# A change to a kernel

A Trainium2 kernel in raw Bass. Each change is traced through the code before it is run; then its result is given, and at the end why.

## The inputs

From the reference program:

~~~python
kernel_name = 'mk_recurrent_d1_jaxref_r8_3ea9d3'
~~~

The reference program's inputs, by name, type and shape:

~~~text
L0_attn_x: float32 [4, 512, 128]
L0_attn_Wq: float32 [8, 128, 128]
L0_attn_Wk: float32 [8, 128, 128]
L0_attn_Wv: float32 [8, 128, 128]
L0_ffn_ln_g: float32 [128]
L0_ffn_ln_b: float32 [128]
L0_ffn_w_qkv: float32 [3072, 128]
L0_ffn_w_lo: float32 [128, 1024]
L0_ffn_rt_q: float32 [2, 128]
L0_ffn_rt_kv: float32 [2, 128]
L0_ffn_qnorm_g: float32 [2, 128]
L0_ffn_cnorm_g: float32 [2, 128]
L0_ffn_null_kv: float32 [2, 2, 16, 1, 64]
L0_ffn_w_q: float32 [2, 1024, 128]
L0_ffn_w_kv: float32 [2, 2048, 128]
L0_ffn_w_out: float32 [2, 128, 1024]
~~~

## The kernel

This version passes the check below. Parts that the changes do not touch are left out, as marked.

~~~python
from contextlib import ExitStack
import numpy as np
import concourse.bass as bass
from concourse import mybir
P = 128
B, N, D = 4, 512, 128
BLK = N // P
NB = B * BLK
HA = 8
DH = 64
H = 16
PAIRS = H // 2
W = 64
NW = N // W
ON_ACT = (3, 4)
WQ = NW - 1
G = 2
NQ, NKV = 32, 128
# ... lines 19 to 22 left out
Q_ROWS = WQ * B * G
Q_AT = 64
# ... lines 25 to 28 left out
SCALE = DH**-0.5
UNITS = 4
# ... lines 31 to 34 left out
AX = mybir.AxisListType
# ... lines 36 to 39 left out
def shape_constants():
# ... lines 41 to 53 left out
    own = late == odd
# ... lines 55 to 73 left out
    c["iota"] = np.tile(np.arange(1, P + 1, dtype=f), (P, 1))
    h4, qq = np.arange(P) // NQ, np.arange(P) % NQ
# ... lines 76 to 79 left out
def build(nc, dram, out):
    ctx = ExitStack()
    with ctx:
        def sb(name, shape, dt=F32):
            return ctx.enter_context(nc.sbuf_tensor(name, shape, dt))
        def sem(name):
            return ctx.enter_context(nc.semaphore(name))
        x = sb("x", [P, NB, D])
        xhat = sb("xhat", [P, NB, D])
# ... lines 89 to 92 left out
        ident = sb("ident", [P, P])
# ... lines 94 to 104 left out
        iota = sb("iota", [P, P])
        own = sb("own", [P, H])
# ... lines 107 to 115 left out
        NK = sb("NK", [P, G, H])
# ... lines 117 to 129 left out
        kvcol = sb("kvcol", [P, 2, 4])
# ... lines 131 to 135 left out
        early = sb("early", [P, EARLY])
        STAGE = 13824
        stage = sb("stage", [P, STAGE])
        def part(region, at, shape):
            size = int(np.prod(shape))
            names = "abcdef"[:len(shape)]
            v = region[:, at:at + size]
            if len(shape) == 1:
                return v, at + size
            spec = f"p ({' '.join(names)}) -> p {' '.join(names)}"
            return v.rearrange(spec, **{n: s for n, s in zip(names, shape)}), at + size
# ... lines 147 to 182 left out
        yT, o = part(stage, o, [2, N])
        vN, o = part(stage, o, [2, BLK, D])
        simA, o = part(stage, o, [2, 3, N])
# ... lines 186 to 188 left out
        pB, o = part(stage, o, [2, NW, P])
        pTB, o = part(stage, o, [NW, P])
        vS, o = part(stage, o, [2, BLK, P])
        vB, o = part(stage, o, [2, BLK, P])
        assert o <= before_routed, o
        o = routed_weights
        rc, o = part(stage, o, [2, 2, N])
        rs, o = part(stage, o, [2, 2, N])
        axB, o = part(stage, STAGE - 2 * N, [2, N])
        rot, o = part(early, 0, [2, 2, N])
        qkT, o = part(early, after_b, [2, 2, 2, N])
# ... lines 200 to 204 left out
        qsel, o = part(early, o, [G, B, 2 * P])
        pC, o = part(early, o, [3, 4, P])
        U, o = part(early, o, [WQ, H, NQ])
        assert o <= dead_in_b - PAIRS * D, o
        OHQ, o = part(early, dead_in_b, [NB, P])
        assert o <= after_b, o
        axC, o = part(early, after_b, [H, WQ, NQ])
# ... lines 212 to 218 stand in the diff
        sN, o = part(stage, o, [2, BLK, D])
        assert o <= routed_weights, o
        o = routed_weights
# ... lines 222 to 233 stand in the diff
        rsC = sb("rsC", [P, 3, 4])
        riC = sb("riC", [P, WQ * 4])
        pnall = sb("pnall", [P, WQ * 4])
        pn16 = sb("pn16", [P, WQ * 4, 4])
        pnT = sb("pnT", [H, WQ * NQ])
        ps = ctx.enter_context(nc.psum_tensor("ps", [P, 8, N], F32))
# ... lines 240 to 259 left out
        w_in = sem("w_in")
# ... lines 261 to 272 left out
        pv_done = sem("pv_done")
        sT_in = sem("sT_in")
        codes = sem("codes")
# ... lines 276 to 282 stand in the diff
        vB_in = sem("vB_in")
        vS_zero = sem("vS_zero")
        vS_in = sem("vS_in")
# ... lines 286 to 293 left out
        loc_in = sem("loc_in")
        code_out = sem("code_out")
        qcode_in = sem("qcode_in")
# ... lines 297 to 303 stand in the diff
        u_dve = sem("u_dve")
        null_out = sem("null_out")
        null_in = sem("null_in")
# ... lines 307 to 333 left out
        def at_least(eng, s, n):
            if not isinstance(n, int) or n > 0:
                eng.wait_ge(s, n)
# ... lines 337 to 351 left out
                   [(1, 0, 2 * P, N)]]
        block = ctx.enter_context(nc.Block())
        J_GA, J_WV, J_XNT, J_XLNT, J_END = 0, 2, 4, 8, 12
# ... lines 355 to 362 stand in the diff
            xv = dram["x"].rearrange("b (k p) d -> p (b k) d", p=P)
            for b in range(B):
                sp.dma_start(x[:, b * BLK:(b + 1) * BLK, :], xv[:, b * BLK:(b + 1) * BLK, :]).then_inc(s_x[b], 16)
            sp.dma_start(aq[:], dram["Wq"].rearrange("h e d -> e h d")).then_inc(s_wa, 16)
            sp.dma_start(ak[:], dram["Wk"].rearrange("h e d -> e h d")).then_inc(s_wa, 16)
            sp.dma_start(ident[:], dram["ident"]).then_inc(s_ident, 16)
            sp.dma_start(bv, dram["bv"]).then_inc(s_wb, 16)
            sp.dma_start(bo, dram["bo"]).then_inc(s_wb, 16)
            sp.dma_start(rtq[:], dram["rt_q"]).then_inc(s_const, 16)
            sp.dma_start(rtk[:], dram["rt_kv"]).then_inc(s_const, 16)
            sp.dma_start(lng[:], dram["ln_g"]).then_inc(s_const, 16)
            sp.dma_start(lnb[:], dram["ln_b"]).then_inc(s_const, 16)
            sp.dma_start(qg[:], dram["qg"]).then_inc(s_const, 16)
            sp.dma_start(cg[:], dram["cg"]).then_inc(s_const, 16)
            sp.dma_start(nkv[:], dram["null"]).then_inc(s_const, 16)
            tiles = [causal, cos, sin, windowf, rmask, rinvk, half, eps, iota, own, fold]
            for name, t in zip(CONSTS[1:], tiles):
                sp.dma_start(t[:], dram[name]).then_inc(s_const, 16)
            sp.dma_start(wvT, dram["WvT"]).then_inc(s_wv, 16)
# ... lines 382 to 399 stand in the diff
                sp.dma_start(ov[:, b * BLK:(b + 1) * BLK, :], res[:, b * BLK:(b + 1) * BLK, :]).then_inc(s_out, 16)
            sp.wait_ge(s_out, 16 * B)
        @block.gpsimd
        def _(pool):
# ... lines 404 to 411 left out
            for w in range(KV_W0, WQ):
                for g in range(G):
                    at = kv_row(w, g, 0)
                    pool.tensor_copy(flat[:, at:at + (B - 1) * (KV_ROWS + 1) + 1:KV_ROWS + 1],
                                     rtk[:, g:g + 1].broadcast_to([P, B]))
            flat = RTq.rearrange("p c r -> p (c r)")
            for w in range(WQ):
                for g in range(G):
                    at = w * B * Q_ROWS + q_row(w, g, 0)
                    last = pool.tensor_copy(flat[:, at:at + (B - 1) * (Q_ROWS + 1) + 1:Q_ROWS + 1],
                                            rtq[:, g:g + 1].broadcast_to([P, B]))
            pool.drain()
            pool.tensor_copy(identb[:], ident[:]).then_inc(s_rt, 1)
            for i, t in enumerate((nkb, nvb)):
                for hf in range(2):
                    rows = slice(hf * DH, (hf + 1) * DH)
                    pool.drain()
                    for g in range(G):
                        flat = t[rows, g].rearrange("p a b -> p (a b)")
                        last = pool.tensor_copy(flat[:, hf::H + 2], nkv[rows, i, g, :])
            last.then_inc(s_null, 1)
# ... lines 433 to 436 left out
            def head(h):
                at_least(pool, y_out, 4 * h)
# ... lines 439 to 442 left out
            for qk in range(2):
                for f in range(2):
                    to = wqk[:, qk, f].rearrange("p j (a h d) -> p (j a) h d", a=2, h=2)
                    t = pool.tensor_scalar(to, wqk_in[:, :, qk, :, f, :], (SCALE, 1.0)[qk], None, ALU.mult)
            t.then_inc(s_wq, 1)
            with pool.Fori(2, HA) as h:
                head(h)
            def add(s):
                k, qk = s % 2, s % 2
# ... lines 452 to 458 stand in the diff
                        to = to.rearrange("p (r i t) -> p i r t", r=2, t=W)
                        a, b = (v.rearrange("p (i r t) -> p i r t", r=2, t=W) for v in (a, b))
                    pool.tensor_tensor(to, a, b, (ALU.subtract, ALU.add)[f]).then_inc(rot_in, 1)
            def shifted(u):
# ... lines 463 to 465 left out
                pool.tensor_copy(vS[0:W, u % 2], vB[0:W, u % 2])
                pool.drain()
                pool.tensor_copy(vS[W:P, u % 2, 1:BLK], vB[W:P, u % 2, 0:BLK - 1]).then_inc(vS_in, 1)
                pool.drain()
            def pick_columns(b):
                if b == 0:
                    pool.wait_ge(qcode_in, 1)
                for j in range(BLK):
                    for g in range(G):
                        r = g * B + b
                        t = pool.tensor_scalar(OHQ[:, b * BLK + j, g * W:(g + 1) * W], iota[:, 0:W],
                                               qcode[:, j, r:r + 1], None, ALU.is_equal)
                t.then_inc(ohq_in, 1)
            add(0)
            pool.drain()
            pool.wait_ge(pv_done, B)
            pool.memset(vS[W:P, :, 0, :], 0.0).then_inc(vS_zero, 1)
            pool.drain()
# ... lines 484 to 494 stand in the diff
            def onehots(g, b, it, k):
                at_least(pool, gx_out, it * 6 + k - 1)
                col = (k + 1 - KV_W0) * G * B + g * B
# ... lines 498 to 519 stand in the diff
                        pool.wait_ge(loc_in, B)
                        pool.memset(oT[:], 0.0).then_inc(oT_zero, 1)
            sequences(pool, sequence)
            for b in range(B):
                pool.wait_ge(y_ready, b + 1)
                pool.wait_ge(ft_in, 3 * b + 3)
                pool.tensor_tensor(sN[:, b % 2].rearrange("p j n -> p (j n)"),
                                   sN[:, b % 2].rearrange("p j n -> p (j n)"),
                                   yN[:, b % 2].rearrange("p j n -> p (j n)"), ALU.mult).then_inc(sy_ready, 1)
        @block.tensor
        def _(pe):
            def bank(i, n=1):
                return ps[:, i] if n == 1 else ps[:, i:i + n]
            def job(k):
                at_least(pe, prep_in, k - 3)
                return bank(4 + k % 4)
            def product(to, j, lhs, rhs):
                for k in range(4):
                    h = 8 * (j // 2) + 2 * k + j % 2
                    rows = slice(DH * (h % 2), DH * (h % 2 + 1))
                    t = pe.matmul(to[:, k * D:(k + 1) * D], lhs[rows, h // 2, :], rhs[rows, h // 2, :],
# ... lines 541 to 543 left out
            for j in range(2):
                to = job(J_GA + j)
                for k in range(4):
                    t = pe.matmul(to[:, k * D:(k + 1) * D], aq[:, 4 * j + k, :], ak[:, 4 * j + k, :],
# ... lines 548 to 551 left out
            for j in range(2):
                to = job(J_WV + j)
# ... lines 554 to 556 left out
            for b in range(B):
                to = job(J_XNT + b)
                pe.wait_ge(s_xn, b + 1)
                for k in range(BLK):
                    t = pe.transpose(to[:, k * P:(k + 1) * P], xn[:, b * BLK + k, :], ident[:])
                t.then_inc(prep_out, 1)
            for b in range(B):
                to = job(J_XLNT + b)
                pe.wait_ge(s_xh2, b + 1)
                for k in range(BLK):
                    t = pe.transpose(to[:, k * P:(k + 1) * P], xh2[:, b * BLK + k, :], ident[:])
# ... lines 568 to 574 left out
            for w in range(WQ):
                for b in range(B):
                    t = pe.matmul(ps[Q_AT:Q_AT + Q_ROWS, 1, 0:W], RTq[:, w * B + b, :],
                                  xnT[:, b, W * (w + 1):W * (w + 2)],
# ... lines 579 to 584 left out
            for b in range(B):
                pe.matmul(bank(b), identb[:], zerob[:], start=True, stop=False)
            def a_y(h, b, jobs=0):
                u = 4 * h + b
# ... lines 589 to 595 stand in the diff
                pe.wait_ge(y_in, u + 1)
                for k in range(BLK):
                    t = pe.matmul(ps[:, 7, k * D:(k + 1) * D], xnT[:, b, k * P:(k + 1) * P],
                                  wvT[:, bass.ds(h, 1), :].rearrange("p o d -> p (o d)"), start=True, stop=True)
                t.then_inc(v_out, 1)
            def a_scores(h, b, s):
# ... lines 602 to 604 left out
                if s == 0:
                    at_least(pe, diag_in, u)
                else:
                    at_least(pe, relu_in, 2 * u + s - 2)
                for m, at, q0, q1 in A_STEPS[s]:
                    t = pe.matmul(ps[:, 4 + s, at:at + q1 - q0], xnT[:, b, m * P:(m + 1) * P],
                                  yT[:, b % 2, q0:q1], start=True, stop=True)
                t.then_inc(sc_out, 1)
            def a_sums(h, b, s):
# ... lines 614 to 619 left out
                for m, at, q0, q1 in A_STEPS[s]:
                    t = pe.matmul(ps[:, b, q0:q1], vN[:, b % 2, m, :], simA[:, b % 2, s, at:at + q1 - q0],
                                  start=False, stop=False, skip_group_check=True)
                return t
            def weights(job, prior):
                pe.wait_ge(v_in, prior)
                at_least(pe, w_in, job)
                if job == 0:
                    pe.wait_ge(s_wc, 64)
                if job == W_NULL:
                    pe.wait_ge(s_null, 1)
                    for g in range(G):
                        for p in range(PAIRS):
                            pe.matmul(ps[:, 7, g * H:(g + 1) * H], cq[:, g * PAIRS + p, :], nkb[:, g, p, :],
                                      start=(p == 0), stop=(p == PAIRS - 1))
                        for p in range(PAIRS):
                            t = pe.matmul(ps[0:H, 7, P * (g + 1):P * (g + 2)], nvb[:, g, p, :],
                                          co[:, g * PAIRS + p, :], start=(p == 0), stop=(p == PAIRS - 1))
                elif job < W_NULL:
                    t = product(bank(7), job, cq, ck)
                else:
                    t = product(bank(7), job - W_W2C, cv, co)
# ... lines 642 to 644 left out
            def b_project(s):
                j, qk = divmod(s, 2)
                b, p = divmod(2 * j, PAIRS)
                if s > 0:
                    pe.wait_ge(roped, s)
                for f in range(2):
                    t = pe.matmul(bank(f), wqk[:, qk, f, p // 2, :], xlnT[:, b, :], start=True, stop=True)
                t.then_inc(qk_out, 1)
            a_y(0, 0)
            a_v(0, 0)
            def head(h, first, last):
                for b in range(UNITS):
# ... lines 657 to 663 stand in the diff
                    elif not first:
                        a_sums(h - 1, UNITS - 1, 2)
                    if last and b > 0:
                        close(b - 1)
                    if not more:
                        pe.wait_ge(s_wq, 1)
                        pe.wait_ge(sT_in, 2)
                        b_project(0)
                    if more:
                        a_y(nh, nb, at if (first or last) and b > 0 else 0 if first else W_NULL + 1)
                    a_scores(h, b, 1)
                    if more and jobs:
                        a_v(nh, nb)
                    a_sums(h, b, 0)
                    if jobs and more:
                        weights(jobs[0], prior=4 * h + b + 2)
# ... lines 680 to 683 left out
                    if jobs and more:
                        weights(jobs[1], prior=4 * h + b + 2)
                    if first and b == UNITS - 1:
                        weights(W_NULL, prior=4 * h + b + 2)
            sweep(pe, HA, head)
            b_project(1)
            a_sums(HA - 1, UNITS - 1, 2)
            close(UNITS - 1)
            def code_columns():
                pe.wait_ge(codes, 1)
                for c in range(4):
                    n = min(P, CTX - c * P)
                    pe.transpose(ps[0:n, 4, c * KV_ROWS:(c + 1) * KV_ROWS], RE[0:KV_ROWS, c * P:c * P + n],
                                 ident[0:KV_ROWS, 0:KV_ROWS])
                rows = slice(Q_AT, Q_AT + Q_ROWS)
                pe.transpose(ps[:, 5, 0:Q_ROWS], qhalf[rows, :], ident[rows, rows]).then_inc(code_out, 1)
            def b_values(u):
                b, p = divmod(u, PAIRS)
# ... lines 702 to 709 left out
            def b_scores(u):
                if u > 0:
                    pe.wait_ge(exp_in, 2 * u)
                for h in range(2):
# ... lines 714 to 720 stand in the diff
                    for h, odd in ((0, 0), (1, 1), (0, 1), (1, 0)):
                        rows = slice(DH * h, DH * (h + 1))
                        w = 2 * i + odd
                        if odd or i == 0:
                            keys = kT[rows, :, i, :]
                        else:
                            keys = flat[rows, W * i:W * (i + 4)].rearrange("p (c t) -> p c t", t=W)[:, 0:4:3, :]
                        to = ps[W * odd:W * (odd + 1), 4 + h, i * P:(i + 1) * P]
                        t = pe.matmul(to.rearrange("p (c t) -> p c t", t=W), qT[rows, W * w:W * (w + 1)], keys,
# ... lines 730 to 732 left out
            def b_turn_probs(u):
                pe.wait_ge(vB_in, min(u + 2, NU))
                if u > 0:
                    pe.wait_ge(pT_in, 2 * u)
                for h in range(2):
                    pe.wait_ge(norm_in, 2 * u + h + 1)
                    for i in range(BLK):
                        t = pe.transpose(ps[:, 2 + h, i * P:(i + 1) * P], pB[:, u % 2, BLK * h + i, :], ident[:])
                    t.then_inc(pT_out, 1)
            def b_mix(u):
# ... lines 743 to 746 left out
                for i in range(BLK):
                    for odd in range(2):
                        w = 2 * i + odd
                        for h in range(2):
                            rows = slice(DH * h, DH * (h + 1))
                            t = pe.matmul(ps[rows, 6, W * w:W * (w + 1)], (vB if odd else vS)[:, u % 2, i, rows],
                                          pTB[:, BLK * h + i, W * odd:W * (odd + 1)], start=True, stop=True)
                            if w == NW - 1:
                                t.then_inc(ax_out, 1)
            def b_out(u):
                b, p = divmod(u, PAIRS)
# ... lines 758 to 761 left out
            def pick_queries(b):
                pe.wait_ge(ohq_in, b + 1)
                if b < 2:
                    pe.wait_ge(roped, NU)
                else:
                    pe.wait_ge(qsel_in, b - 1)
                for j in range(BLK):
                    t = pe.matmul(ps[:, b % 2, j * P:(j + 1) * P], xhat[:, b * BLK + j, :],
# ... lines 770 to 782 stand in the diff
            for u in range(NU):
                b_scores(u)
                if u > 0:
                    b_turn_probs(u - 1)
                if u > 1:
                    b_out(u - 2)
                if u > 0:
# ... lines 790 to 797 stand in the diff
                    pick_queries(at + 1)
            end = NU - 1
            pe.wait_ge(exp_in, 2 * NU)
            def gather(b, it, k):
                at_least(pe, xt_in, it * 6 + k)
                if k > 0:
# ... lines 804 to 813 stand in the diff
                at_least(pe, xn_in, it * 6 + k + 1)
                pe.transpose(ps[:, 4, P:2 * P], XN[:, k, :], ident[:]).then_inc(xt_out, 1)
            def expand(g, b, it, s):
                if s > 1:
                    at_least(pe, (u_act, u_dve)[s % 2], it * 4 + s // 2)
                elif s == 0:
                    at_least(pe, cout_in, it - 1)
                for i in range(2):
                    t = pe.matmul(ps[:, s % 2, i * WQ * NQ:(i + 1) * WQ * NQ], G2[:, g * H + 2 * s + i, :],
# ... lines 823 to 839 stand in the diff
                elif w >= 3:
                    pe.wait_ge(cexp_in, it * WQ + w - 2)
                for hg in range(4):
# ... lines 843 to 846 left out
            def turn_probs(it, w):
                pe.wait_ge(cnorm_in, it * WQ + w + 1)
                at_least(pe, cpT_in, it * WQ + w)
                for hg in range(4):
                    t = pe.transpose(ps[:, 3, hg * P:(hg + 1) * P], pC[:, w % 3, hg, :], ident[:])
                t.then_inc(cpT_out, 1)
            def mix(it, w):
                n = W if w == 0 else P
                pe.wait_ge(cpT_in, it * WQ + w + 1)
                at_least(pe, cax_in, it * WQ + w)
                pe.matmul(ps[:, 2, :], XN[0:n, max(w - 1, 0), :], pTC[0:n, w % 2, :],
                          start=True, stop=True).then_inc(cax_out, 1)
            def null_probs(it):
                pe.wait_ge(pn16_in, it + 1)
                for w in range(WQ):
                    t = pe.matmul(ps[0:H, 1, 256 + w * NQ:256 + (w + 1) * NQ],
# ... lines 863 to 865 left out
            def project(g, it, part):
                if part == 0:
                    pe.wait_ge(cax_in, it * WQ + WQ)
                for h in range(part * H // 2, (part + 1) * H // 2):
                    pe.matmul(ps[:, 0, 0:WQ * NQ], W2C[:, g * H + h, :],
                              axC[:, h].rearrange("p w q -> p (w q)"), start=(h == 0), stop=False)
                if part == 1:
                    pe.wait_ge(pnT_in, it + 1)
                    pe.matmul(ps[:, 0, 0:WQ * NQ], NV[:, g, :], pnT[:], start=False, stop=True).then_inc(cout_out, 1)
            def sequence(g, b, it, before):
                if before:
                    pg, _, pit = before
# ... lines 878 to 883 stand in the diff
                    turn_probs(pit, 5)
                else:
                    b_turn_probs(end)
                turn(it, 0)
                expand(g, b, it, 2)
                if before:
                    mix(pit, 4)
                expand(g, b, it, 3)
                if before:
# ... lines 893 to 898 left out
                if before:
# ... lines 900 to 903 left out
                expand(g, b, it, 7)
                if before:
                    mix(pit, 6)
# ... lines 907 to 913 stand in the diff
                if before:
                    project(pg, pit, 0)
                else:
# ... lines 917 to 923 stand in the diff
                    project(pg, pit, 1)
                for w in range(WQ - 3):
                    if w + 3 <= 5:
# ... lines 927 to 933 left out
            def turn_back(b, early=True, late=True):
                at_least(pe, ft_in, 3 * b)
                if early:
                    for j in range(BLK):
                        to = slice(j * P, (j + 1) * P)
                        t = pe.transpose(ps[:, 4, to], OHQ[:, b * BLK + j, :], ident[:])
                    t.then_inc(ft_out, 1)
                    for j in range(BLK):
                        to = slice(j * P, (j + 1) * P)
                        t = pe.transpose(ps[:, 7, to], sT[:, b, to], ident[:])
                    t.then_inc(ft_out, 1)
                if late:
                    for j in range(BLK):
                        to = slice(j * P, (j + 1) * P)
                        t = pe.transpose(ps[:, 6, to], oT[:, b, j].rearrange("p g s -> p (g s)"), ident[:])
                    t.then_inc(ft_out, 1)
            def spread(b):
                pe.wait_ge(ft_in, 3 * b + 3)
                at_least(pe, y_ready, b)
                for j in range(BLK):
                    to = slice(j * P, (j + 1) * P)
                    pe.matmul(ps[:, 5, to], OHS[:, b % 2, j, :], oN[:, b % 2, j, :], start=True, stop=False)
                    t = pe.matmul(ps[:, 5, to], loc[:, b, to], ident[:], start=False, stop=True)
# ... lines 957 to 977 left out
        def _(act):
# ... lines 979 to 983 left out
            def job(k):
# ... lines 985 to 990 left out
            def by_half(to, j):
                at = 8 * (j // 2) + j % 2
# ... lines 993 to 1000 left out
            for b in range(B):
                act.activation(xnT[:, b, :], job(J_XNT + b), ACT.Copy).then_inc(prep_in, 1)
            for b in range(B):
                act.activation(xlnT[:, b, :], job(J_XLNT + b), ACT.Identity, bias=lnb[:, 0:1],
                               scale=lng[:, 0:1]).then_inc(prep_in, 1)
            act.activation(cgs[:], cg[:], ACT.Copy, scale=SCALE)
            act.wait_ge(r_start, 1)
            def descend(i, first=False):
                if not first:
                    act.wait_ge(r_u, i)
                act.activation(RE[:], rmask[:] if first else RU[:], ACT.Exp, scale=eps[:, 0, bass.ds(i, 1)],
# ... lines 1012 to 1022 left out
            def weights(job):
                act.wait_ge(w_out, job + 1)
                blocks = ps[:, 7, :].rearrange("p (a b) -> p a b", b=D)
                if job == W_NULL:
                    for g in range(G):
                        act.activation(NK[:, g, :], ps[:, 7, g * H:(g + 1) * H], ACT.Copy, scale=qg[:, g:g + 1])
                    t = act.activation(NV[:], ps[0:H, 7, P:P * (1 + G)].rearrange("p (g d) -> p g d", g=G), ACT.Copy)
                else:
                    to, gain, j = (G2, qg, job) if job < W_NULL else (W2C, cg, job - W_W2C)
                    g = j * G // 8
                    t = act.activation(by_half(to, j), blocks, ACT.Copy, scale=gain[:, g:g + 1])
                t.then_inc(w_in, 1)
            a_y(0, 0)
            def head(h, first=False, last=False, steps=False, jobs=None):
# ... lines 1037 to 1043 stand in the diff
                    a_relu(h, b, 2)
                    if steps:
                        descend(4 * h + b, first=(first and b == 0))
                    if busy:
                        weights(jobs + 2 * b + 1)
                if jobs == 0:
                    weights(W_NULL)
            head(0, first=True, steps=True, jobs=0)
# ... lines 1052 to 1055 left out
            head(HA - 1, last=True, jobs=W_W2C)
            def b_exp(u, h):
# ... lines 1058 to 1060 left out
                for i in range(BLK):
                    at = BLK * h + i
                    t = act.activation(pB[:, u % 2, at, :], ps[:, 4 + h, i * P:(i + 1) * P], ACT.Exp,
                                       bias=nmB[:, u % 2, at:at + 1], accum_out=rsB[:, u % 2, at:at + 1])
# ... lines 1065 to 1076 left out
                act.wait_ge(vB_out, u + 1)
                act.activation(vB[:, u % 2], ps[:, 2, :].rearrange("p (k d) -> p k d", d=P), ACT.Copy).then_inc(vB_in, 1)
            def b_local(b):
                act.wait_ge(out_done, PAIRS * (b + 1))
# ... lines 1081 to 1087 stand in the diff
                    b_probs(u - 1)
                b_exp(u, 0)
                b_exp(u, 1)
                if u > 0:
                    b_mixed(u - 1)
                if u + 1 < NU:
# ... lines 1094 to 1096 left out
            end = NU - 1
# ... lines 1098 to 1103 left out
            def expanded(g, it, s):
                act.wait_ge(u_out, it * 8 + s + 1)
                act.activation(U[:, :, 2 * s:2 * s + 2, :].rearrange("p w h q -> p h w q"),
                               ps[:, 0, 0:2 * WQ * NQ].rearrange("p (h w q) -> p h w q", h=2, q=NQ),
                               ACT.Copy, scale=cgs[:, g:g + 1]).then_inc(u_act, 1)
            def probs(it, w):
                n, k = (W if w == 0 else P), w % 3
# ... lines 1111 to 1115 left out
            def probs_turned(it, w):
                n = W if w == 0 else P
                act.wait_ge(cpT_out, it * WQ + w + 1)
                at_least(act, cax_out, it * WQ + w - 1)
# ... lines 1120 to 1204 left out
        def _(dve):
# ... lines 1206 to 1223 left out
            dve.tensor_scalar(var3[:, 0, :], mv[:, :, 1], 1e-5, None, ALU.add).then_inc(s_var, 1)
# ... lines 1225 to 1236 left out
            dve.tensor_scalar(var3[:, 2, :], tmp3[:, 0, :], 1e-24 / D, 2.0**40, ALU.max, ALU.mult).then_inc(s_var, 1)
# ... lines 1238 to 1268 left out
            def pick(rows, n):
# ... lines 1270 to 1276 left out
            def a_diag(h, b):
                dve.wait_ge(sc_out, 3 * (4 * h + b) + 1)
                blocks = lambda t: t.rearrange("p (m n) -> p m n", n=P)
                dve.scalar_tensor_tensor(out=blocks(simA[:, b % 2, 0, :]), in0=blocks(ps[:, 4, :]), scalar=0.0,
                                         in1=causal[:].unsqueeze(1).broadcast_to([P, BLK, P]),
                                         op0=ALU.max, op1=ALU.mult).then_inc(diag_in, 1)
# ... lines 1283 to 1302 left out
            def sums(b):
                dve.wait_ge(pv_done, b + 1)
                dve.tensor_tensor(sT[:, b, :], ps[:, b, :], xnT[:, b, :], ALU.add).then_inc(sT_in, 1)
            PICK_UNITS = (HA - 1 - STEP_HEADS) * UNITS
            assert NKV // 8 == 2 * PICK_UNITS
            def head(h, first=False, steps=False, picks=False, last=False):
                for b in range(UNITS):
                    a_diag(h, b)
                    if picks:
                        pick(slice(0, KV_ROWS), CTX)
                    if not (last and b == UNITS - 1):
                        a_v(*((h, b + 1) if b < UNITS - 1 else (h + 1, 0)))
                    if steps and not (first and b == 0):
                        descend(4 * h + b)
                    if picks:
                        pick(slice(0, KV_ROWS), CTX)
                        if b % (UNITS * PICK_UNITS // (NQ // 8) // UNITS) == 0:
                            pick(qrows, W)
                    if last:
# ... lines 1322 to 1325 left out
            head(0, first=True, steps=True)
# ... lines 1327 to 1331 left out
            head(HA - 1, last=True)
            def b_rope(s):
                k = s % 2
                dve.wait_ge(qk_out, s + 1)
                if s >= 2:
                    dve.wait_ge(rot_in, 2 * (s - 1))
                for to, table in ((rc, cos), (rs, sin)):
                    t = dve.tensor_tensor(to[:, k], ps[:, 0:2], table[:].unsqueeze(1).broadcast_to([P, 2, N]), ALU.mult)
                t.then_inc(roped, 1)
            dve.wait_ge(w_in, W_NULL + 1)
# ... lines 1342 to 1347 stand in the diff
            dve.tensor_copy(kvcode[:, 0:3, :], ps[:, 4, 0:3 * KV_ROWS].rearrange("p (c r) -> p c r", c=3))
            dve.tensor_copy(kvcode[0:W, 3, :], ps[0:W, 4, 3 * KV_ROWS:4 * KV_ROWS])
            dve.tensor_copy(qrow_t[:], ps[:, 5, 0:Q_ROWS])
# ... lines 1351 to 1354 left out
            dve.tensor_tensor(qcode[:, 1:, :], odd_even[:, :, 0, :], odd_even[:, :, 1, :], ALU.add)
# ... lines 1356 to 1358 left out
            dve.tensor_tensor(rcnt[:], rcount[:, :, 0:B], rcount[:, :, B:], ALU.add)
            dve.drain()
            dve.tensor_scalar(rcnt[:], rcnt[:], 1.0, 2.0, ALU.add, ALU.mult)
            dve.drain()
            dve.reciprocal(rcnt[:], rcnt[:])
            def b_max(u):
                for h in range(2):
                    dve.wait_ge(sim_out[h], 2 * (u + 1))
                    dve.tensor_reduce(nmB[:, u % 2, BLK * h:BLK * (h + 1)], ps[:, 4 + h].rearrange("p (i n) -> p i n", n=P),
                                      AX.X, ALU.max, negate=True).then_inc(max_in, 1)
            def b_norm(u, h):
                at = slice(BLK * h, BLK * (h + 1))
                dve.wait_ge(exp_in, 2 * u + h + 1)
                dve.reciprocal(riB[:, at], rsB[:, u % 2, at])
                dve.drain()
                dve.tensor_tensor(pB[:, u % 2, at], pB[:, u % 2, at],
# ... lines 1375 to 1390 stand in the diff
                    picked(at + 1)
            dve.memset(pC[:, 0], 0.0)
            def expanded(g, it, s):
                dve.wait_ge(u_out, it * 8 + s + 1)
# ... lines 1395 to 1415 stand in the diff
                dve.tensor_tensor(nm, nm, null, ALU.min)
                dve.drain()
                dve.tensor_tensor(dnC[:, k, :], nm, null, ALU.subtract).then_inc(cmax_in, 1)
            def norms(it, w):
                n, k = (W if w == 0 else P), w % 3
                dve.wait_ge(cexp_in, it * WQ + w + 1)
                at = slice(4 * w, 4 * w + 4)
                dve.tensor_tensor(riC[:, at], rsC[:, k, :], pnC[:, at], ALU.add)
                dve.drain()
                dve.reciprocal(riC[:, at], riC[:, at])
                dve.drain()
                dve.tensor_tensor(pC[:, k, :, 0:n], pC[:, k, :, 0:n],
                                  riC[:, at].unsqueeze(2).broadcast_to([P, 4, n]), ALU.mult).then_inc(cnorm_in, 1)
            def probs_turned(it, w):
                n = W if w == 0 else P
                dve.wait_ge(cpT_out, it * WQ + w + 1)
                at_least(dve, cax_out, it * WQ + w - 1)
                dve.tensor_copy(pTC[0:n, w % 2, :], ps[0:n, 3, :]).then_inc(cpT_in, 1)
            def spread_null(it):
                dve.drain()
                dve.tensor_tensor(pnall[:], pnC[:], riC[:], ALU.mult)
                dve.drain()
                at_least(dve, pnT_out, it)
                dve.tensor_tensor(pn16[:], pnall[:].unsqueeze(2).broadcast_to([P, WQ * 4, 4]),
                                  own[:, 0:4].unsqueeze(1).broadcast_to([P, WQ * 4, 4]),
                                  ALU.mult).then_inc(pn16_in, 1)
            def null_turned(it):
                dve.wait_ge(pnT_out, it + 1)
                dve.tensor_copy(pnT[:], ps[0:H, 1, 256:256 + WQ * NQ]).then_inc(pnT_in, 1)
            def sequence(g, b, it, before):
                expanded(g, it, 1)
                if before:
                    pit = before[2]
                    norms(pit, 6)
                    probs_turned(pit, 5)
                expanded(g, it, 3)
                if before:
# ... lines 1453 to 1470 stand in the diff
            sequences(dve, sequence)
            it = LAST[2]
            norms(it, 6)
            probs_turned(it, 5)
            spread_null(it)
            probs_turned(it, 6)
            def mean(b):
                dve.wait_ge(fin_out, b + 1)
                at_least(dve, sy_ready, b - 1)
                dve.tensor_tensor(yN[:, b % 2], ps[:, 5, :].rearrange("p (j n) -> p j n", j=BLK),
                                  rcnt[:, :, b:b + 1].broadcast_to([P, BLK, D]), ALU.mult).then_inc(y_ready, 1)
            mean(0)
            null_turned(it)
            for b in range(B):
# ... lines 1485 to 1487 left out
                dve.scalar_tensor_tensor(out=eN[:, k], in0=eN[:, k], scalar=1.0, in1=sN[:, k], op0=ALU.add, op1=ALU.mult)
# ... lines 1489 to 1491 left out
                dve.tensor_tensor(res[:, b * BLK:(b + 1) * BLK, :], eN[:, k], x[:, b * BLK:(b + 1) * BLK, :],
                                  ALU.add).then_inc(res_in, 1)
                if b + 2 == B:
                    mean(b + 1)
def kernel(L0_attn_x, L0_attn_Wq, L0_attn_Wk, L0_attn_Wv, L0_ffn_ln_g, L0_ffn_ln_b, L0_ffn_w_qkv, L0_ffn_w_lo,
# ... lines 1497 to 1501 left out
    inner = H * DH
    qkv = a(L0_ffn_w_qkv)
    rows = lambda w: w.reshape(PAIRS, P, D).transpose(1, 0, 2)
    grouped = lambda w: w.reshape(G * PAIRS, P, D).transpose(1, 0, 2)
    kv, null = a(L0_ffn_w_kv), a(L0_ffn_null_kv)
# ... lines 1507 to 1527 left out
~~~

## The check

Each version is built for the chip and then run in the instruction-level simulator with its race detector on. The run must end, and the outputs must be finite and agree with the reference within bounds. A version can fail by a data race, a semaphore race, a deadlock, NaN or inf, wrong values, a read of memory that it has not written, or a refusal by the build. The simulator fills memory that was never written with NaN and refuses most reads of bytes that still belong to an earlier tile.

## Change 1, to the kernel above

~~~diff
--- before.py
+++ after.py
@@ -212,7 +212,6 @@
         pTC, o = part(early, o, [2, 4 * P])
         assert o <= EARLY, o
         o = 0
-        ntmp, o = part(stage, o, [WQ, H])
         oT, o = part(stage, o, [B, BLK, G, W])
         OHS, o = part(stage, o, [2, BLK, P])
         oN, o = part(stage, o, [2, BLK, D])
@@ -222,12 +221,11 @@
         XN, o = part(stage, o, [6, D])
         XT, o = part(stage, o, [2, P])
         OH, o = part(stage, o, [2, 4, P])
-        qrep, o = part(stage, o, [WQ, 4, NQ])
         yN, o = part(stage, o, [2, BLK, D])
         eN, o = part(stage, o, [2, BLK, D])
         res, o = part(stage, o, [NB, D])
         assert o <= STAGE, o
-        nsC = sb("nsC", [P, WQ * 4])
+        nsC = sb("nsC", [P, G, B, WQ + 1, 4])
         nmC = sb("nmC", [P, 3, 4])
         dnC = sb("dnC", [P, 3, 4])
         pnC = sb("pnC", [P, WQ * 4])
@@ -276,7 +274,7 @@
         qk_out = sem("qk_out")
         roped = sem("roped")
         rot_in = sem("rot_in")
-        qk_placed = [sem("q_placed"), sem("k_placed")]
+        qk_placed = [[sem("q_placed_a"), sem("q_placed_b")], [sem("k_placed_a"), sem("k_placed_b")]]
         s_wq = sem("s_wq")
         sim_out = [sem("sim_a"), sem("sim_b")]
         vB_out = sem("vB_out")
@@ -297,7 +295,6 @@
         ohq_in = sem("ohq_in")
         qsel_out = sem("qsel_out")
         qsel_in = sem("qsel_in")
-        rep_in = sem("rep_in")
         oT_zero = sem("oT_zero")
         u_out = sem("u_out")
         u_act = sem("u_act")
@@ -355,8 +352,9 @@
         STEP_HEADS = NITER // UNITS
         NU = B * PAIRS
         NG = NU // 2
-        PLACED = 2 * 2 * 2 * 16
-        LATE = 2 * UNITS
+        PLACED = 2 * 2 * 16
+        W2C_LATE = 8
+        W2C_IN_A = 8 - W2C_LATE
         W_NULL, W_W2C = 2 * UNITS, 2 * UNITS + 1
         @block.sync
         def _(sp):
@@ -382,18 +380,19 @@
             for t, name in ((cq, "cq"), (ck, "ck"), (cv, "cv"), (co, "co")):
                 sp.dma_start(t, dram[name]).then_inc(s_wc, 16)
             sp.dma_start(wqk_in.rearrange("p a k h f d -> p a (k h f d)"), dram["wqk"]).then_inc(s_wqk, 16)
-            for s in range(NU):
-                j, qk = divmod(s, 2)
+            def place(j, qk, a):
+                sp.wait_ge(rot_in, 2 * (2 * j + qk + 1))
+                for f in range(2):
+                    for h in range(2):
+                        at, to = W * a + DH // 2 * h, DH * h + DH // 2 * f
+                        sp.dma_start(qkT[to:to + DH // 2, j % 2, qk, a, :],
+                                     rot[at:at + DH // 2, qk, f, :]).then_inc(qk_placed[qk][a], 16)
+            for j in range(NG):
                 if j >= 2:
                     for h in range(2):
                         sp.wait_ge(sim_out[h], 4 * (j - 1))
-                for f in range(2):
-                    sp.wait_ge(rot_in, 2 * s + f + 1)
-                    for a in range(2):
-                        for h in range(2):
-                            at, to = W * a + DH // 2 * h, DH * h + DH // 2 * f
-                            sp.dma_start(qkT[to:to + DH // 2, j % 2, qk, a, :],
-                                         rot[at:at + DH // 2, s % 2, f, :]).then_inc(qk_placed[qk], 16)
+                for qk, a in ((0, 0), (1, 0), (0, 1), (1, 1)) if j == 0 else ((0, 0), (0, 1), (1, 0), (1, 1)):
+                    place(j, qk, a)
             ov = out.rearrange("b (k p) d -> p (b k) d", p=P)
             for b in range(B):
                 sp.wait_ge(res_in, b + 1)
@@ -452,7 +451,8 @@
                 pool.wait_ge(sT_in, 2 if s == 0 else B)
                 pool.wait_ge(roped, s + 1)
                 if s >= 2:
-                    pool.wait_ge(qk_placed[qk], PLACED * (s // 2))
+                    for a in range(2):
+                        pool.wait_ge(qk_placed[qk][a], PLACED * (s // 2))
                 for f in range(2):
                     to, a, b = rot[:, k, f, :], rc[:, k, f, :], rs[:, k, 1 - f, :]
                     if qk == 1:
@@ -484,11 +484,12 @@
             add(1)
             shifted(0)
             add(2)
+            add(3)
             for u in range(NU):
                 if u + 1 < NU:
                     shifted(u + 1)
-                if u + 3 < NU:
-                    add(u + 3)
+                if u + 4 < NU:
+                    add(u + 4)
                 if u < B:
                     pick_columns(u)
             pool.wait_ge(qsel_in, B)
@@ -498,22 +499,12 @@
                 pool.tensor_copy(kvcol[:, k % 2, :].unsqueeze(2), kvcode[:, :, bass.ds(b + col, 1)])
                 pool.drain()
                 for c in range((k + 3) // 2):
-                    rows = min(P, W * (k + 2) - c * P)
-                    if rows < P:
-                        pool.drain()
-                    t = pool.tensor_scalar(OH[0:rows, k % 2, c, :], iota[0:rows, :], kvcol[0:rows, k % 2, c:c + 1],
+                    t = pool.tensor_scalar(OH[:, k % 2, c, :], iota[:], kvcol[:, k % 2, c:c + 1],
                                            None, ALU.is_equal)
                 t.then_inc(oh_in, 1)
-                if rows < P:
-                    pool.drain()
             def sequence(g, b, it, before):
                 onehots(g, b, it, 1)
                 onehots(g, b, it, 2)
-                at_least(pool, null_out, it)
-                src = qsel[:, g, bass.ds(b, 1), NQ:].rearrange("p o (w q) -> p (o w) q", q=NQ)
-                for r in range(4):
-                    c = pool.tensor_copy(qrep[:, :, r, :], src)
-                c.then_inc(rep_in, 1)
                 for k in range(3, 6):
                     onehots(g, b, it, k)
                     if k == 3 and not before:
@@ -589,7 +580,7 @@
                 pe.wait_ge(g_loaded, h + 1)
                 at_least(pe, v_in, u)
                 if jobs:
-                    pe.wait_ge(w_in, min(jobs, W_W2C + LATE // 2))
+                    pe.wait_ge(w_in, min(jobs, W_W2C + W2C_IN_A))
                 pe.matmul(bank(7), gscr[:], xnT[:, b, :], start=True, stop=True).then_inc(y_out, 1)
             def a_v(h, b):
                 u = 4 * h + b
@@ -657,7 +648,7 @@
                     nh, nb = (h, b + 1) if b < UNITS - 1 else (h + 1, 0)
                     more = not (last and b == UNITS - 1)
                     at = 2 * b + (0 if first else W_W2C)
-                    jobs = (at, at + 1) if first or (last and b < LATE // 4) else ()
+                    jobs = (at, at + 1) if first or (last and 2 * b < W2C_IN_A) else ()
                     a_scores(h, b, 0)
                     if b > 0:
                         a_sums(h, b - 1, 2)
@@ -714,7 +705,7 @@
                     pe.matmul(bank(4 + h), identb[:], windowb[:], start=True, stop=True)
                 j, a = divmod(u, 2)
                 for qk in range(2):
-                    pe.wait_ge(qk_placed[qk], PLACED * (j + 1))
+                    pe.wait_ge(qk_placed[qk][a], PLACED * (j + 1))
                 qT, flat = qkT[:, j % 2, 0, a, :], qkT[:, j % 2, 1, a, :]
                 kT = flat.rearrange("p (r i t) -> p r i t", r=2, t=W)
                 for i in range(BLK):
@@ -770,13 +761,16 @@
                                   OHQ[:, b * BLK + j, :], start=True, stop=True)
                 t.then_inc(qsel_out, 1)
             def late_weights(n):
-                for job in range(W_W2C + LATE // 2 + n, W_W2C + LATE // 2 + n + 2):
+                for job in range(W_W2C + W2C_IN_A + n, W_W2C + W2C_IN_A + n + 2):
                     weights(job, prior=UNITS * HA)
             b_values(0)
+            code_columns()
             late_weights(0)
-            code_columns()
             b_project(2)
             late_weights(2)
+            b_project(3)
+            late_weights(4)
+            late_weights(6)
             pe.wait_ge(qcode_in, 1)
             pe.wait_ge(w_in, W_W2C + 8)
             pe.wait_ge(vS_zero, 1)
@@ -790,8 +784,8 @@
                     b_mix(u - 1)
                 if u + 1 < NU:
                     b_values(u + 1)
-                if u + 3 < NU:
-                    b_project(u + 3)
+                if u + 4 < NU:
+                    b_project(u + 4)
                 elif u + 2 >= NU:
                     at = 2 * (u + 2 - NU)
                     pick_queries(at)
@@ -804,10 +798,9 @@
                     at_least(pe, oh_in, it * 5 + k)
                 n = 1 if k == 0 else (k + 3) // 2
                 for c in range(n):
-                    rows = P if k == 0 else min(P, W * (k + 2) - c * P)
-                    onehot = ident[:] if k == 0 else OH[0:rows, k % 2, c, :]
+                    onehot = ident[:] if k == 0 else OH[:, k % 2, c, :]
                     t = pe.matmul(ps[:, 4, 0:D], onehot,
-                                  xhat[0:rows, bass.ds(b * BLK + c, 1), :].rearrange("p o d -> p (o d)"),
+                                  xhat[:, bass.ds(b * BLK + c, 1), :].rearrange("p o d -> p (o d)"),
                                   start=(c == 0), stop=(c == n - 1))
                 t.then_inc(gx_out, 1)
             def turn(it, k):
@@ -823,17 +816,20 @@
                                   qsel[:, g, bass.ds(b, 1), NQ:].rearrange("p o n -> p (o n)"),
                                   start=True, stop=True)
                 t.then_inc(u_out, 1)
-            def nulls(g, it):
-                at_least(pe, rep_in, it + 1)
-                pe.wait_ge(u_dve, it * 4 + 4)
-                for w in range(WQ):
-                    t = pe.matmul(ps[:, 1, w * H:(w + 1) * H], qrep[:, w].rearrange("p r q -> p (r q)"),
-                                  NK[:, g, :], start=True, stop=True)
+            def nulls():
+                for g in range(G):
+                    for b in range(B):
+                        for hf in range(2):
+                            n = min(P, (WQ - 4 * hf) * NQ)
+                            at = (g * B * 2 + b * 2 + hf) * H
+                            t = pe.matmul(ps[0:n, 5, at:at + H], qsel[:, g, b, NQ + hf * P:NQ + hf * P + n], NK[:, g, :],
+                                          start=True, stop=True)
                 t.then_inc(null_out, 1)
             def scores(it, w):
                 k, n = max(w - 1, 0), (W if w == 0 else P)
                 pe.wait_ge(xt_in, it * 6 + k + 1)
                 if w == 0:
+                    pe.wait_ge(null_in, 1)
                     pe.wait_ge(u_act, it * 4 + 4)
                     pe.wait_ge(u_dve, it * 4 + 4)
                     at_least(pe, cexp_in, it * WQ)
@@ -878,6 +874,7 @@
                 gather(b, it, 0)
                 if not before:
                     pe.wait_ge(qsel_in, B)
+                    nulls()
                 expand(g, b, it, 0)
                 expand(g, b, it, 1)
                 if before:
@@ -907,7 +904,6 @@
                 else:
                     b_out(end)
                 gather(b, it, 2)
-                nulls(g, it)
                 scores(it, 0)
                 scores(it, 1)
                 turn(it, 2)
@@ -917,7 +913,6 @@
                     pe.wait_ge(loc_in, B)
                 scores(it, 2)
                 if before:
-                    pe.wait_ge(null_in, it + 1)
                     null_probs(pit)
                 turn_probs(it, 0)
                 if before:
@@ -1037,7 +1032,7 @@
                 for b in range(UNITS):
                     if not (last and b == UNITS - 1):
                         a_y(*((h, b + 1) if b < UNITS - 1 else (h + 1, 0)))
-                    busy = jobs is not None and not (last and b >= LATE // 4)
+                    busy = jobs is not None and not (last and 2 * b >= W2C_IN_A)
                     a_relu(h, b, 1)
                     if busy:
                         weights(jobs + 2 * b)
@@ -1081,7 +1076,7 @@
                 act.activation(loc[:, b, :], ps[:, 7, :], ACT.Copy).then_inc(loc_in, 1)
             act.preload_act_table_set("exp_and_others")
             b_valued(0)
-            for job in range(W_W2C + LATE // 2, W_W2C + LATE):
+            for job in range(W_W2C + W2C_IN_A, W_W2C + 8):
                 weights(job)
             for u in range(NU):
                 if u > 0:
@@ -1342,6 +1337,7 @@
             b_rope(0)
             b_rope(1)
             sums(UNITS - 1)
+            b_rope(2)
             dve.wait_ge(code_out, 1)
             dve.memset(kvcode[:, 3], 0.0)
             dve.drain()
@@ -1375,16 +1371,18 @@
                                   riB[:, at].unsqueeze(2).broadcast_to([P, BLK, P]), ALU.mult).then_inc(norm_in, 1)
             dve.wait_ge(pv_done, B)
             def picked(b):
+                if b == 0:
+                    dve.wait_ge(qk_placed[1][1], PLACED * NG)
                 dve.wait_ge(qsel_out, b + 1)
                 dve.tensor_copy(qsel[:, :, b, :].rearrange("p g (j s) -> p g j s", s=W),
                                 ps[:, b % 2, :].rearrange("p (j g s) -> p g j s", g=G, s=W)).then_inc(qsel_in, 1)
-            b_rope(2)
+            b_rope(3)
             for u in range(NU):
                 b_max(u)
                 b_norm(u, 0)
                 b_norm(u, 1)
-                if u + 3 < NU:
-                    b_rope(u + 3)
+                if u + 4 < NU:
+                    b_rope(u + 4)
                 elif u + 2 >= NU:
                     at = 2 * (u + 2 - NU)
                     picked(at)
@@ -1395,21 +1393,22 @@
                 dve.tensor_scalar(U[:, :, 2 * s:2 * s + 2, :].rearrange("p w h q -> p h w q"),
                                   ps[:, 1, 0:2 * WQ * NQ].rearrange("p (h w q) -> p h w q", h=2, q=NQ),
                                   cgs[:, g:g + 1], None, ALU.mult).then_inc(u_dve, 1)
-            def null_logits(it):
-                dve.wait_ge(null_out, it + 1)
-                dve.tensor_tensor(ntmp, ps[:, 1, 0:WQ * H].rearrange("p (w h) -> p w h", h=H),
-                                  own[:].unsqueeze(1).broadcast_to([P, WQ, H]), ALU.mult)
-                dve.drain()
-                dve.tensor_reduce(nsC[:], ntmp.rearrange("p w (a b) -> p (w a) b", b=4), AX.X, ALU.add,
-                                  negate=True)
-                dve.drain()
-                dve.tensor_scalar(nsC[:], nsC[:], SCALE, None, ALU.mult).then_inc(null_in, 1)
-                dve.drain()
-            def maxima(it, w):
+            def null_logits():
+                dve.wait_ge(null_out, 1)
+                for wi in range(4):
+                    for h4 in range(4):
+                        pick = 1 if wi < WQ - 4 else 2
+                        got = ps[NQ * wi:NQ * (wi + 1), 5, 0:2 * P].rearrange("p (m a b) -> p m a b", a=4, b=4)
+                        to = nsC[NQ * h4:NQ * (h4 + 1)].rearrange("p g b (f w) a -> p (g b f) w a", f=2)
+                        t = dve.tensor_scalar(to[:, 0:2 * G * B:pick, wi, :], got[:, 0:2 * G * B:pick, :, h4], -SCALE,
+                                              None, ALU.mult)
+                t.then_inc(null_in, 1)
+                dve.drain()
+            def maxima(g, b, it, w):
                 n, k = (W if w == 0 else P), w % 3
                 dve.wait_ge(csim_out, it * WQ + w + 1)
                 nm = nmC[:, k, :]
-                null = nsC[:, 4 * w:4 * w + 4]
+                null = nsC[:, g, bass.ds(b, 1), w, :].rearrange("p o a -> p (o a)")
                 dve.tensor_reduce(nm, ps[:, 5 + k, :].rearrange("p (h n) -> p h n", n=P)[:, :, 0:n], AX.X,
                                   ALU.max, negate=True)
                 dve.drain()
@@ -1453,18 +1452,19 @@
                     probs_turned(pit, 6)
                     spread_null(pit)
                 expanded(g, it, 5)
+                if not before:
+                    null_logits()
                 expanded(g, it, 7)
-                null_logits(it)
-                maxima(it, 0)
-                maxima(it, 1)
+                maxima(g, b, it, 0)
+                maxima(g, b, it, 1)
                 norms(it, 0)
-                maxima(it, 2)
+                maxima(g, b, it, 2)
                 if before:
                     null_turned(pit)
                 norms(it, 1)
                 probs_turned(it, 0)
                 for w in range(WQ - 3):
-                    maxima(it, w + 3)
+                    maxima(g, b, it, w + 3)
                     norms(it, w + 2)
                     if w + 1 not in ON_ACT:
                         probs_turned(it, w + 1)
~~~

### Trace

1. Hunks in order.
 - Stage layout: `ntmp` and `qrep` go; later stage parts shift down; `nsC` becomes [P, G, B, WQ+1, 4] (2·4·8·4 = 256 fp32, 1 KiB).
 - `qk_placed` becomes four semaphores [qk][a]; `PLACED` becomes 64; `rep_in` goes; `LATE` becomes `W2C_LATE = 8`, so `W2C_IN_A = 0`.
 - sync: `place(j, qk, a)` waits both halves of `rot_in`, with a special order at j == 0.
 - Pool: `add` waits two semaphores; `add(3)` in the prologue, then `add(u+4)`; one-hots over full rows; `qrep` copies removed.
 - PE: W2C jobs all late; `code_columns` before `late_weights(0)`; `b_project(3)`; `nulls()` once into bank 5; `scores` waits `null_in`.
 - ACT: `busy` and the late job range.
 - DVE: `b_rope(2)` earlier, `b_rope(3)`; `picked` waits `qk_placed[1][1]`; `null_logits()` once; `maxima` takes g and b.

2. Placement counts. WQ = 7, NU = 4·8 = 32, NG = 16. `place` issues f×h = 4 DMAs of 16, so 64 on `qk_placed[qk][a]`; `PLACED = 2*2*16 = 64`. `b_scores(u)` waits for `PLACED*(j+1)` on its own a. Could group j+1's DMAs fill group j's count? Group j+1 reads `rot` at s = 2(j+1)+qk, and `add(s)` waits both a's at `PLACED*(s//2)` = 64(j+1). Pool's `rot_in` for s is therefore after group j is complete, and `place` waits for `rot_in` 2(2j+qk+1). So every increment of group j precedes the next group's on that semaphore.

3. Order at j == 0: (0,0),(1,0),(0,1),(1,1). (1,0) waits `rot_in` ≥ 4, which needs `add(1)`, and `add(1)` has no placement wait. `add(2)` waits [0][0] and [0][1] at 64; [0][1] follows (1,0), which needs only `add(1)`. Pool's order is add(0), vS memset, add(1), shifted(0), add(2), add(3). `shifted(0)` waits on left-out lines, presumably `vB_in`. No cycle through sync. For j ≥ 2 sync waits `sim_out[h]` 4(j-1): two per unit, so units up to 2(j-1)-1 scored, which frees buffer j%2, last used by j-2 (units 2j-4, 2j-3, count 4(j-1)). Matching.

4. Is a lead of four deadlock-free? At Pool u=0: shifted(1), add(4), pick_columns(0). `add(4)` needs `roped` 5 and placement of s=2 (64·2 on qk 0). Placement j=1 needs `rot_in` 6 and 8, from add(2), add(3). add(3) needs placement j=0 of qk 1. DVE: b_rope(3) before the loop, then b_max(0), norms, b_rope(4). b_rope(s) waits `qk_out` s+1 and `rot_in` 2(s-1). b_rope(3) needs `rot_in` 4, from add(1); b_rope(4) needs 6, from add(2). PE: b_project(2) waits `roped` 2, b_project(3) waits `roped` 3, available from the moved b_rope(2).

5. b_rope(2) now precedes `dve.wait_ge(code_out, 1)`. It waits `qk_out` 3 from `b_project(2)` and `rot_in` 2 from `add(0)`. PE before b_project(2): b_values(0), code_columns, late_weights(0). code_columns waits `codes`, which DVE produces somewhere left out but after pick in A-phase; passing code already ran it before b_project(2). late_weights(0) waits `w_in`, from ACT. ACT order: b_valued(0) then weights jobs 9..16. ACT's weights(9) waits `w_out` 10. PE `weights(job)` waits `w_in` ≥ job: 9 jobs 0..8 are done in head 0, so 9 is met. `add(0)` waits `sT_in` 2, `roped` 1: fine. `b_project(2)` waits `roped` 2, from b_rope(1), before `sums(UNITS-1)`.

6. Is the DVE wait on `w_in`, W_NULL+1 = 9, before b_rope(0) still right? It guards stage regions rc/rs; `W_NULL + 1` is unchanged. Which weights does `routed_weights` hold? rc and rs begin at `routed_weights` in stage, after vB's assert `o <= before_routed`. The raw cq, ck, cv, co live in left-out lines. The asserts name `before_routed` and `routed_weights`, suggesting `cq, ck` occupy the place of rc/rs and cv/co elsewhere. Already in the old code, jobs 13..16 (`W_W2C + LATE//2` = 9+4) ran after rope 0 and 1 were issued and read `cv`, `co`, so rc/rs cannot overlap all of those.

7. Job `product(bank(7), j, cv, co)` uses h = 8*(j//2)+2k+j%2, pair indices h//2 = 4*(j//2)+k. Jobs 0..3 read pairs 0..7, jobs 4..7 read pairs 8..15. In the old code jobs 0..3 ran in phase A; now pairs 0..7 of cv and co are read late, after phase B buffers begin to be written. Do B-phase buffers lie over pairs 0..7? The assert `o <= dead_in_b - PAIRS * D` before OHQ places U's end 8·128 = 1024 columns below `dead_in_b`. That shape suggests a weight of PAIRS*D columns kept live below `dead_in_b`, and OHQ at `dead_in_b` written in the u loop.

8. Which late writes could land on pairs 0..7 before the late jobs? `rot` at early 0 is [2,2,N] = 2048 columns, written by add(0) after `sT_in` 2; `qkT` at `after_b` is 4096 columns. `OHQ` at `dead_in_b` is [NB,P] = 2048 columns = G·PAIRS·D, exactly one grouped weight. Pool writes it in pick_columns(0) after `qcode_in` and `add(4)`. `add(4)` needs `roped` 5, b_rope(4) follows b_norm(0), which needs b_scores(0), after `pe.wait_ge(w_in, W_W2C + 8)`. So OHQ is safe. `qsel`, `pC` and `U` are late, and pB/pTB lie in stage, written by ACT after all late jobs. `vB` is written by ACT in b_valued(0), before its late weights; `vS` by Pool. Both end under `before_routed`.

9. So the risk is rot, qkT, rc, rs, vB, vS against cv/co pairs 0..7. rot and qkT are written as soon as add(0) finishes, possibly before late_weights. Where cv and co begin is in left-out lines (147–182 and 200–204). The diff changes no region offset in early, while it does make all eight jobs late; the printed lines do not show an overlap.

10. W2C target: `W2C` (left out) receives writes later than before. The old late half wrote pairs 8..15 then; heads 0..7 now too. Its location is unseen.

11. Bank 7 in late phase: weights use bank 7; `prior=UNITS*HA` = 32 `v_in`. b_out uses bank 7 later, after `w_in` 17. `code_columns` writes banks 4 and 5, read by DVE; late_weights does not touch them. b_project writes banks 0, 1: b_project(3) waits `roped` 3, and `sums(3)` on bank 3 is untouched. `a_sums` of b=0,1 banks were read by `sums`, `sT_in` 2.

12. PE b_scores(0) needs `qcode_in` 1; DVE gets there after b_rope(2), then code copies. code_out was issued by PE before late_weights. `vS_zero` needs `pv_done`. No cycle.

13. `picked(0)` waits `qk_placed[1][1]` 1024, because `qsel` may cover rot. At u=30 it needs place(15,1,1), which needs rot_in 64 from add(31) at Pool u=27 and `sim_out` 4·14 = 56, units 0..27. Reached. Are [1][0], [0][*] also complete? For j = 15 sync order is (0,0),(0,1),(1,0),(1,1), and issue order is not completion order. `qsel` sits after `early` o from the left-out lines; a DMA reading `rot` unfinished on [0][0], [0][1], [1][0] would race a DVE write of it. But `picked(0)` waits `qsel_out` 1, and PE reaches pick_queries(0) only after b_scores(30), which waits both [qk][0] at 64·16. [0][1] is not waited until b_scores(31).14. Old code waited all of group 15 through `b_scores(30)`; now [0][1] is covered for `picked(0)` only if `qsel` avoids rot's qk 0 upper rows, or if its DMA has landed. `qsel`'s offset is left out. Meanwhile [0][1] is issued several units earlier, but nothing printed on DVE proves its completion.

15. `nulls()`: 16 products into bank 5 columns 0..255, n = 128 or 96. Bank 5's last readers (ACT exp) are covered by `exp_in` 64. DVE reads partition block wi, m = (g,b,f); for wi = 3 only f = 0, so rows 96..127 of 96-row outputs are unread. `to` writes nsC quadrant h4, slot w = 4f+wi; slot 7 is never read. Picking column 4a+h4 equals the old `own` mask sum if `own` selects h%4. `scores` waits `null_in` 1 before bank 5 is reused. Bank 1: `null_probs` follows `scores(it,0)`, which waits `u_dve` it·4+4, replacing the removed wait.

16. One-hots: the k = 1 tile c = 1 now includes rows 64..127, positions beyond the 192 available. 192 ≥ 128 picks, so masked positions should keep code 0 and `iota` starts at 1; kvcode's tail is memset to 0. Dropped drains guarded partial rows only; `kvcol` still has its own drain.

17. Forecast: every printed count and cycle closes. The riskiest access is `picked(0)` writing `qsel` over rot, for which `dve.wait_ge(qk_placed[1][1], PLACED * NG)` together with b_scores(30)'s waits closes three of four; the fourth, and cv/co's place, rest on unseen offsets. A pass is likelier than not, with a data race the main alternative.

Verdict before the run: it passes the check (chance of passing: 64 in 100).

### Result

The version passed the check.

## Why change 1 passed

A near version failed with a data race:

~~~text
RaceCondition: Single-core race (core 0)
WRITE(early) without proper synchronization with prior op READ(early) that updates k_placed_b to 976, but this WRITE only waited on k_placed_b >= 960. The prior op is SDMA packets on HWDGE queue of SP (qSPDynamicHW) engines 0,1,2,3,4,5,6,7,8,9,10,11,12,13,14,15 (#285 on engine 0).
Prior Instruction I-429 :  SP DMACopy wait:S[rot_in]>=64 out=[dt.float32@early_set+13824:[[14848, 32], [1, 512]]] in=[dt.float32@early_set+951296:[[14848, 32], [1, 512]]] queue=qSPDynamicHW mode=Copy oob_is_err=True cce_op=AluOpType.bypass single_packet=False ant_dge_precooked=False  update:S[k_placed_b]+=16
[cut]
~~~

From that version to this one:

~~~diff
--- before.py
+++ after.py
@@ -1372,4 +1372,6 @@
             dve.wait_ge(pv_done, B)
             def picked(b):
+                if b == 0:
+                    dve.wait_ge(qk_placed[1][1], PLACED * NG)
                 dve.wait_ge(qsel_out, b + 1)
                 dve.tensor_copy(qsel[:, :, b, :].rearrange("p g (j s) -> p g j s", s=W),
~~~

The easiest place to break is the end of the placements. `b_scores(u)` now waits only for its own half, `pe.wait_ge(qk_placed[qk][a], PLACED * (j + 1))`. So `pick_queries(0)`, issued after `b_scores(30)`, has only a=1 counts of 64·15 = 960 behind it, from `b_scores(29)`. The old wait of 128·16 = 2048 at `b_scores(30)` covered both halves.

The near version lacks only `dve.wait_ge(qk_placed[1][1], PLACED * NG)`. Its message gives exactly that gap: 960 waited for, 976 needed. I-429 reads offset 951296 = 64·14848 + 1024, which is `rot[64:96, 1, 0, :]`, the first of the last four copies. The writer is unnamed; likely it is `picked(0)` copying into `qsel`, which the added line guards.

At 1024 the last placement has finished. `b_scores(30)` covers [0][0] and [1][0]. For [0][1], the Trainium skill's DMA page says a semaphore write lands only after every earlier write of that SDMA engine, and 32 partitions use k = 16. The [0][1] copies go out earlier on the same queue, so 1024 covers them too. The deciding rule is that a compute engine's write over the source of sync-queue copies must wait, directly or through a chain of waits, for the full count of the copies reading those bytes, or for that of later copies issued on the same queue, on SDMA engines that include theirs; the message shows the missing wait, and the code supplies the counts.

On a chip. No chip run of this version is shown, and a pass in the simulator leaves that open.

The trace in hindsight. The forecast was right. Step 13, with the `picked(0)` wait and the `b_scores(30)` waits, decided it.

Step 14's "nothing printed on DVE proves its completion" is false: [1][1] at 64·16 = 1024 proves it, because the (0,1) copies of j = 15 are issued before (1,1) on the same queue and all use 16 engines. Step 17's "closes three of four" is false for the same reason; all four are closed.

Steps 6 to 10 on where `cv`, `co` and `W2C` lie, and step 16 on masked codes, rested on left-out lines. The pass settles those doubts for the simulator only. Step 10's "heads 0..7 now too" is a miscount: by `h = 8 * (j // 2) + 2 * k + j % 2`, jobs 0..3 cover heads 0..15, which are the pairs 0..7 of step 7.

To carry over. When one DMA semaphore is split in two, look for each later writer over the copies' source that relied on the joint count, and give it a wait for the full count of the last copies issued. Of the copies that may still be in flight when the last ones are issued and that count on another semaphore, that wait covers only those issued on the same queue, on SDMA engines that the last copies use too.
